# A change to a kernel

A Trainium2 kernel in Tile for eight cores. Each change is traced through the code before it is run; then its result is given, and at the end why.

## The inputs

From the reference program:

~~~python
kernel_name = 'mk_seq_postln_d1_jaxref_r4_66ff6c'
~~~

The reference program's inputs, by name, type and shape, before any split over the cores:

~~~text
L0_attn_hidden_states: bfloat16 [1, 2048, 512]
L0_attn_w_qa: bfloat16 [384, 512]
L0_attn_q_a_ln_w: bfloat16 [384]
L0_attn_w_qb: bfloat16 [3072, 384]
L0_attn_w_kva: bfloat16 [192, 512]
L0_attn_kv_a_ln_w: bfloat16 [128]
L0_attn_w_kvb: bfloat16 [4096, 128]
L0_attn_w_o: bfloat16 [512, 2048]
L0_ffn_weight: bfloat16 [512, 512]
L0_ffn_scale_weight: bfloat16 [512]
L0_ffn_bias: bfloat16 [512]
~~~

## The kernel

This version passes the check below.

~~~python
import numpy as np
import concourse.bass as bass
from concourse import mybir
from concourse.libnrt import PhysicalAddress
from concourse.replica_groups import get_dma_mask_from_physical, logical_to_physical_core_id
F32 = mybir.dt.float32
BF16 = mybir.dt.bfloat16
ACT = mybir.ActivationFunctionType
ALU = mybir.AluOpType
AX = mybir.AxisListType
GROUPS = [list(range(8))]
def input_shard_spec():
    return {}
def _tables():
    import ml_dtypes
    inv_freq = 1.0 / 10000.0 ** (np.arange(0, 64, 2, dtype=np.float32) / 64)
    t = np.arange(2048, dtype=np.float32)
    fr = np.outer(t, inv_freq.astype(np.float32)).astype(np.float32)
    cos, sin = np.cos(fr), np.sin(fr)
    qtab = np.zeros((8, 2, 128, 256), np.float32)
    for i in range(8):
        rows = np.arange(256) * 8 + i
        c, s = cos[rows].T, sin[rows].T
        qtab[i] = np.concatenate([c, c, c, c], axis=0), np.concatenate([s, s, s, s], axis=0)
    r, k = np.arange(128)[:, None] // 16, np.arange(128)[:, None] % 16
    j = np.arange(16)[None, :]
    mask = np.stack([(k < j) | ((k == j) & (r <= i)) for i in range(8)]).astype(np.float32)
    turn = np.zeros((128, 128), np.float32)
    e = np.arange(32)
    for src, dst, sign in ((0, 0, 1), (3, 0, -1), (1, 1, 1), (2, 1, 1), (1, 2, 1), (2, 2, 1), (3, 3, 1), (0, 3, -1)):
        turn[32 * src + e, 32 * dst + e] = sign
    cmn = np.concatenate([np.eye(128), turn], axis=1).astype(ml_dtypes.bfloat16)
    rank = np.broadcast_to(np.arange(8, dtype=np.float32)[:, None, None], (8, 128, 16))
    percore = np.concatenate([mask, rank, qtab[:, 0], qtab[:, 1]], axis=2).astype(ml_dtypes.bfloat16)
    return cmn, percore
def kernel(tc, ins, outs):
    nc = tc.nc
    cmn_np, percore_np = _tables()
    cmn_d = nc.inline_tensor(cmn_np, name="cmntab")
    percore_d = nc.inline_tensor(percore_np, name="coretab")
    x = ins["L0_attn_hidden_states"]
    w_qa, w_qb = ins["L0_attn_w_qa"], ins["L0_attn_w_qb"]
    w_kva, w_kvb, w_o = ins["L0_attn_w_kva"], ins["L0_attn_w_kvb"], ins["L0_attn_w_o"]
    q_ln, kv_ln = ins["L0_attn_q_a_ln_w"], ins["L0_attn_kv_a_ln_w"]
    f_w, f_s, f_b = ins["L0_ffn_weight"], ins["L0_ffn_scale_weight"], ins["L0_ffn_bias"]
    out = outs[0]
    FULL = 4096
    NOK = 8
    LMIN, LMAX = 2.0 ** -60, 2.0 ** 60
    SCALE = 192.0 ** -0.5
    with (
        tc.tile_pool(name="cst", bufs=1) as cst,
        tc.tile_pool(name="wrk", bufs=2) as wrk,
        tc.tile_pool(name="wr1", bufs=1) as wr1,
        tc.tile_pool(name="pp", bufs=3) as pp,
        tc.psum_pool(name="psS", bufs=4) as psS,
        tc.tile_pool(name="pp1", bufs=5) as pp1,
        tc.psum_pool(name="psO", bufs=1) as psO,
        tc.psum_pool(name="psM", bufs=1) as psM,
    ):
        wkva = wr1.tile([128, 2, 512], BF16, name="far")
        cmn = cst.tile([128, 256], BF16, name="cmn")
        ident, turn_m = cmn[:, 0:128], cmn[:, 128:256]
        xq = cst.tile([128, 2, 512], BF16, name="xq")
        wqa = cst.tile([128, 3, 512], BF16, name="wqa")
        ctab = cst.tile([128, 544], BF16, name="ctab")
        mk, rank_col, qcos, qsin = ctab[:, 0:16], ctab[:, 16:17], ctab[:, 32:288], ctab[:, 288:544]
        kvln = cst.tile([128, 1], BF16, name="kvln")
        qln = cst.tile([128, 3], BF16, name="qln")
        wqbn = cst.tile([128, 2, 384], BF16, name="wqbn")
        wqbp = cst.tile([128, 8, 384], BF16, name="wqbp")
        wkb = cst.tile([128, 2, 128], BF16, name="wkb")
        wvl = cst.tile([128, 2, 128], BF16, name="wvl")
        wol = cst.tile([128, 4, 256], BF16, name="wol")
        fw = cst.tile([64, 512], BF16, name="fw")
        fs = cst.tile([64, 1], BF16, name="fs")
        share = cst.tile([128, 1344], BF16, name="share")
        wovl = share[:, 0:1024].rearrange("p (h d) -> p h d", h=2)
        fpay = share[:, 1024:1344].rearrange("p (k o) -> p k o", k=5)
        eps6 = cst.tile([128, 1], F32, name="eps6")
        eps5 = cst.tile([128, 1], F32, name="eps5")
        ones = cst.tile([128, 128], BF16, name="ones")
        warm = cst.tile([128, 512], BF16, name="warm")
        pid = nc.partition_id()
        nc.scalar.dma_start(out=cmn[:], in_=cmn_d[:, :])
        nc.scalar.dma_start(out=wkva[:, 0, :], in_=w_kva[0:128, :])
        nc.scalar.dma_start(out=wkva[0:64, 1, :], in_=w_kva[128:192, :])
        nc.gpsimd.dma_start(out=kvln[:], in_=kv_ln[:].rearrange("(j p) -> p j", p=128))
        nc.gpsimd.dma_start(out=qln[:], in_=q_ln[:].rearrange("(j p) -> p j", p=128))
        xrow = x[0]
        xint = xrow.rearrange("(b p i) d -> i p b d", b=2, p=128, i=8)
        first = nc.sync.dma_start(out=xq[:], in_=xint[bass.ds(pid, 1)].squeeze(0))
        nc.scalar.preload_act_table_set("natural_log_exp_and_others")
        nc.vector.memset(ones[:], 1.0)
        nc.vector.memset(warm[:], 0.0)
        nc.vector.memset(eps6[:], 1e-6)
        zf = cst.tile([128, 1024], BF16, name="zf")
        zfin = cst.tile([128, 8, 512], BF16, name="zfin")
        fl = cst.tile([1, 2], BF16, name="fl")
        flall = cst.tile([1, 8, 2], BF16, name="flall")
        cnt = cst.tile([1, 9], F32, name="cnt")
        nc.vector.memset(fl[:], 0.0)
        nc.vector.memset(fpay[:, 4, :], 0.0)
        nc.gpsimd.memset(zfin[:], 0.0)
        nc.vector.memset(eps5[:], 1e-5)
        wqbe = w_qb[:, :].rearrange("(p e r) q -> e r p q", e=2, r=192)
        wqbi = w_qb[:, :].rearrange("(h i r) q -> i r h q", i=8, r=192)[bass.ds(pid, 1)].squeeze(0)
        wkvbi = w_kvb[:, :].rearrange("(i h r) q -> i r h q", i=8, h=2, r=256)[bass.ds(pid, 1)].squeeze(0)
        wkbi = w_kvb[:, :].rearrange("(h i r) q -> i r h q", i=8, h=2, r=256)[bass.ds(pid, 1)].squeeze(0)
        def load_pe(eng, g):
            ps = slice(2 * g, 2 * g + 4)
            for e in range(2):
                eng.dma_start(out=wqbp[64 * e:64 * e + 64, ps, :], in_=wqbe[e, 128:192, ps, :])
        with tc.issue_after(first.ins):
            nc.sync.dma_start(out=wqbn[:], in_=wqbi[0:128])
            nc.sync.dma_start(out=wkb[:], in_=wkbi[0:128])
            nc.sync.dma_start(out=wqa[:], in_=w_qa[:, :].rearrange("(j p) d -> p j d", p=128))
            nc.sync.dma_start(out=ctab[:], in_=percore_d[bass.ds(pid, 1)].squeeze(0))
            load_pe(nc.sync, 0)
        wt = psS.tile([128, 512], F32, name="S")
        for _ in range(8):
            nc.tensor.matmul(wt[:], lhsT=ones[:], rhs=warm[:], start=True, stop=True)
        def transpose_x(src, name):
            dst = cst.tile([128, 4, 256], BF16, name=name)
            for half in range(2):
                ps = psS.tile([128, 2, 256], BF16, name="S")
                for k in range(2):
                    for b in range(2):
                        c = 2 * half + k
                        nc.tensor.transpose(ps[:, k, b * 128:(b + 1) * 128], src[:, b, c * 128:(c + 1) * 128], ident)
                if half:
                    nc.scalar.copy(dst[:, 2:4], ps[:])
                else:
                    nc.vector.tensor_copy(dst[:, 0:2], ps[:])
            return dst
        wkvaT = cst.tile([128, 4, 192], BF16, name="wkvaT")
        ps = psO.tile([128, 4, 192], BF16, name="oA")
        for k in range(4):
            nc.tensor.transpose(ps[:, k, 0:128], wkva[:, 0, k * 128:(k + 1) * 128], ident)
            nc.tensor.transpose(ps[:, k, 128:192], wkva[0:64, 1, k * 128:(k + 1) * 128], ident[0:64, 0:64])
        nc.vector.tensor_copy(wkvaT[:], ps[:])
        xqT = transpose_x(xq, "xqT")
        wcl = cst.tile([128, 2, 3, 128], BF16, name="wcl")
        for h in range(2):
            ps = psM.tile([128, 3, 128], F32, name="my"[h])
            for j in range(3):
                nc.tensor.matmul(ps[:, j, :], lhsT=wqbn[:, h, j * 128:(j + 1) * 128], rhs=wkb[:, h, :], start=True,
                                 stop=True)
            (nc.vector.tensor_copy if h else nc.scalar.copy)(wcl[:, h], ps[:])
        wqaT = cst.tile([128, 4, 384], BF16, name="wqaT")
        for j in range(3):
            ps = psS.tile([128, 4, 128], BF16, name="S")
            for k in range(4):
                nc.tensor.transpose(ps[:, k, :], wqa[:, j, k * 128:(k + 1) * 128], ident)
            (nc.scalar.copy if j == 1 else nc.vector.tensor_copy)(wqaT[:, :, j * 128:(j + 1) * 128], ps[:])
        lat = psO.tile([128, 256], F32, name="oB")
        kpe = psO.tile([64, 256], F32, name="oA")
        for k in range(4):
            nc.tensor.matmul(lat[:], lhsT=wkvaT[:, k, 0:128], rhs=xqT[:, k, :], start=(k == 0), stop=(k == 3))
        for k in range(4):
            nc.tensor.matmul(kpe[:], lhsT=wkvaT[:, k, 128:192], rhs=xqT[:, k, :], start=(k == 0), stop=(k == 3))
        sqk = wr1.tile([128, 256], BF16, name="sqk")
        nc.scalar.activation(sqk[:], lat[:], ACT.Square)
        ssk = psM.tile([128, 256], F32, name="m")
        pay = cst.tile([128, 512], BF16, name="pay")
        kcs = wr1.tile([128, 256], BF16, name="kcs")
        nc.vector.tensor_mul(kcs[0:64], kpe[:], qcos[0:64])
        nc.vector.tensor_mul(kcs[64:128], kpe[:], qsin[0:64])
        sq = wr1.tile([128, 3, 256], BF16, name="sq")
        cqr = cst.tile([128, 3, 256], BF16, name="cqr")
        for j in range(3):
            cq = psS.tile([128, 256], F32, name="S")
            for k in range(4):
                nc.tensor.matmul(cq[:], lhsT=wqaT[:, k, j * 128:(j + 1) * 128], rhs=xqT[:, k, :],
                                 start=(k == 0), stop=(k == 3))
            nc.scalar.activation(sq[:, j], cq[:], ACT.Square)
            nc.vector.tensor_scalar_mul(cqr[:, j, :], cq[:], qln[:, j:j + 1])
            if j == 0:
                nc.tensor.matmul(ssk[:], lhsT=ones[:], rhs=sqk[:], start=True, stop=True)
                rk = wr1.tile([128, 256], F32, name="rk")
                nc.scalar.activation(rk[:], ssk[:], ACT.Ln, bias=eps6[:], scale=1.0 / 128)
                nc.scalar.activation(rk[:], rk[:], ACT.Exp, scale=-0.5)
            elif j == 1:
                kro = psM.tile([128, 256], F32, name="m")
                nc.tensor.matmul(kro[:], lhsT=turn_m, rhs=kcs[:], start=True, stop=True)
                nc.vector.scalar_tensor_tensor(pay[:, 0:256], lat[:], kvln[:], rk[:], ALU.mult, ALU.mult)
        nc.scalar.copy(pay[:, 256:512], kro[:])
        wp = cst.tile([128, 3, 8, 128], BF16, name="wp")
        turn = [0]
        def bank(shape, dt, hot):
            turn[0] += 1
            names = ("m", "y") if not hot else ("m", "S", "y", "S")
            n = names[turn[0] % len(names)]
            return (psS if n == "S" else psM).tile(shape, dt, name=n)
        def proj_wp(g, hot):
            pt = bank([128, 2, 3, 128], BF16, hot)
            for p in range(2):
                for j in range(3):
                    nc.tensor.transpose(pt[:, p, j], wqbp[:, 2 * g + p, j * 128:(j + 1) * 128], ident)
            (nc.scalar.copy if hot and g else nc.vector.tensor_copy)(wp[:, :, 2 * g:2 * g + 2, :].rearrange("c j p d -> c p j d"), pt[:])
        for g in range(2):
            proj_wp(g, True)
        ssq = psO.tile([128, 256], F32, name="oB")
        for j in range(3):
            nc.tensor.matmul(ssq[:], lhsT=ones[:], rhs=sq[:, j, :], start=(j == 0), stop=(j == 2))
        rq = wr1.tile([128, 256], F32, name="rq")
        nc.scalar.activation(rq[:], ssq[:], ACT.Ln, bias=eps6[:], scale=1.0 / 384)
        nc.scalar.activation(rq[:], rq[:], ACT.Exp, scale=-0.5)
        cqn = cst.tile([128, 3, 256], BF16, name="cqn")
        for j in range(3):
            nc.vector.tensor_mul(cqn[:, j, :], cqr[:, j, :], rq[:])
        nc.vector.tensor_mul(qcos, qcos, rq[:])
        nc.vector.tensor_mul(qsin, qsin, rq[:])
        kvall = wr1.tile([128, 8, 512], BF16, name="Sx")
        keys = cst.tile([128, 2, 16, 128], BF16, name="keys")
        vall = cst.tile([128, 16, 128], BF16, name="vall")
        last_dve = [None]
        def gather_keys(g):
            for rot in range(2):
                src = kvall[:, :, 256 * rot + 64 * g:256 * rot + 64 * g + 64].rearrange("p r (b k) -> p b r k", b=4)
                last_dve[0] = nc.vector.tensor_copy(keys[:, rot, 4 * g:4 * g + 4, :].rearrange("p b (r k) -> p b r k", r=8), src)
        def make_v(g):
            ps = psM.tile([128, 4, 128], BF16, name="my"[g % 2])
            for b in range(4):
                nc.tensor.transpose(ps[:, b, :], keys[:, 0, 4 * g + b, :], ident)
            nc.vector.tensor_copy(vall[:, 4 * g:4 * g + 4, :], ps[:])
        wc = cst.tile([128, 16, 3, 128], BF16, name="wc")
        wcr = wc[:].rearrange("p (h r) j d -> p h r (j d)", h=2)
        wclr = wcl[:].rearrange("p h j d -> p h (j d)")
        with tc.collective(replica_groups=GROUPS, shared_outs=[kvall[:], wc[:]], sems=3) as cc:
            inc0 = cc.remote_dma_broadcast_einops(wcr[:, 0], wclr[:, 0], remote_sem=cc.sems[0], repeat="R p f -> S p R f")
            inc1 = cc.remote_dma_broadcast_einops(kvall[:], pay[:], remote_sem=cc.sems[1], repeat="R p f -> S p R f")
            inc2 = cc.remote_dma_broadcast_einops(wcr[:, 1], wclr[:, 1], remote_sem=cc.sems[2], repeat="R p f -> S p R f")
            with tc.issue_after(cc.last_trigger.ins):
                load_pe(nc.gpsimd, 2)
                nc.gpsimd.dma_start(out=wvl[:], in_=wkvbi[128:256])
                nc.gpsimd.dma_start(
                    out=wol[:],
                    in_=w_o[:, :].rearrange("(t p) (i c) -> i p t c", p=128, i=8)[bass.ds(pid, 1)].squeeze(0),
                )
                mine = f_w[:, :].rearrange("(i o) d -> i o d", i=8)[bass.ds(pid, 1)].squeeze(0)
                nc.gpsimd.dma_start(out=fw[:], in_=mine)
                nc.gpsimd.dma_start(out=fs[:], in_=f_s[:].rearrange("(i o u) -> i o u", i=8, u=1)[bass.ds(pid, 1)].squeeze(0))
                nc.gpsimd.dma_start(out=fpay[1:2, 4, :], in_=f_b[:].rearrange("(i o) -> i o", i=8)[bass.ds(pid, 1)])
            cc.wait_inc(cc.sems[0], inc0, acquire=[wcr[:, 0]])
            cc.wait_inc(cc.sems[1], inc1, acquire=[kvall[:]])
            cc.wait_inc(cc.sems[2], inc2, acquire=[wcr[:, 1]])
        qn = cst.tile([128, 16, 256], BF16, name="qn")
        qp = cst.tile([128, 8, 2, 256], BF16, name="qp")
        qpv = qp[:].rearrange("d p e q -> d (p e) q")
        def proj_qp(g, hot):
            pe = bank([128, 2, 256], F32, hot)
            for p in range(2):
                for j in range(3):
                    nc.tensor.matmul(pe[:, p], lhsT=wp[:, j, 2 * g + p, :], rhs=cqr[:, j, :], start=(j == 0),
                                     stop=(j == 2))
            qe = wrk.tile([128, 2, 256], BF16, name="qe")
            nc.scalar.copy(qe[:], pe[:])
            with tc.issue_after(last_dve[0].ins):
              for e in range(2):
                for d, tab in ((0, qcos), (1, qsin)):
                    nc.vector.tensor_mul(qp[64 * d:64 * d + 64, 2 * g:2 * g + 2, e, :], qe[64 * e:64 * e + 64],
                                         tab[64 * e:64 * e + 64].unsqueeze(1).broadcast_to([64, 2, 256]))
        def proj_qn(h, hot):
            pq = bank([128, 2, 256], F32, hot)
            for e in range(2):
                for j in range(3):
                    nc.tensor.matmul(pq[:, e, :], lhsT=wc[:, h + e, j, :], rhs=cqn[:, j, :], start=(j == 0),
                                     stop=(j == 2))
            (nc.vector.tensor_copy if (h // 2) % 2 and not hot else nc.scalar.copy)(qn[:, h:h + 2, :], pq[:])
        gather_keys(0)
        for g in range(2):
            proj_qp(g, True)
        for h in range(0, 8, 2):
            proj_qn(h, True)
        woT = wr1.tile([128, 2, 512], BF16, name="Pn")
        shared = cst.tile([128, 8, 1344], BF16, name="shared")
        wov = shared[:, :, 0:1024].rearrange("p r (h d) -> p r h d", h=2)
        fwT = shared[:, :, 1024:1344].rearrange("p r (k o) -> p k r o", k=5)
        fws = wr1.tile([64, 512], BF16, name="far")
        fsum = cst.tile([64, 1], F32, name="fsum")
        fsb = cst.tile([64, 1], BF16, name="fsb")
        def wo_t(h):
            ps = bank([128, 512], BF16, False)
            for t in range(4):
                nc.tensor.transpose(ps[:, t * 128:(t + 1) * 128], wol[:, t, h * 128:(h + 1) * 128], ident)
            nc.vector.tensor_copy(woT[:, h, :], ps[:])
        def wov_mm(h):
            ps = bank([128, 512], F32, False)
            nc.tensor.matmul(ps[:], lhsT=wvl[:, h, :], rhs=woT[:, h, :], start=True, stop=True)
            nc.vector.tensor_copy(wovl[:, h, :], ps[:])
        def ffn_t():
            nc.vector.tensor_scalar(fws[:], fw[:], fs[:], 0.0, ALU.mult, ALU.add, accum_out=fsum[:])
            nc.vector.tensor_copy(fsb[:], fsum[:])
            ps = bank([128, 4, 64], BF16, False)
            for k in range(4):
                nc.tensor.transpose(ps[:, k, :], fws[:, k * 128:(k + 1) * 128], ident[0:64, 0:64])
            nc.vector.tensor_copy(fpay[:, 0:4, :], ps[:])
            ps = bank([1, 64], F32, False)
            nc.tensor.matmul(ps[:], lhsT=fsb[:], rhs=ident[0:64, 0:64], start=True, stop=True)
            nc.vector.tensor_copy(fpay[0:1, 4, :], ps[:])
        def share_weights():
            with tc.collective(replica_groups=GROUPS, shared_outs=[shared[:]], sems=1) as cc:
                (recv,) = cc.sems
                inc = cc.remote_dma_broadcast_einops(shared[:], share[:], remote_sem=recv, repeat="R p f -> S p R f")
                cc.wait_inc(recv, inc, acquire=[shared[:]])
        fill = []
        for g in (2, 3):
            fill.append([lambda g=g: proj_wp(g, False)])
            fill.append([lambda g=g: proj_qp(g, False)])
            fill.append([lambda h=4 * g: proj_qn(h, False)])
            fill.append([lambda h=4 * g + 2: proj_qn(h, False)])
        fill.append([lambda: wo_t(0), lambda: wo_t(1)])
        fill.append([lambda: wov_mm(0), lambda: wov_mm(1)])
        fill.append([ffn_t, share_weights])
        acc_t, o_t, oT_t, y_t = {}, {}, {}, {}
        last_mm = [None]
        held = []
        def emit_scores(u):
            pair, quads, kb, t0, t1 = u
            n = len(quads)
            q0 = max(t0, 16 * (kb - 8 * pair))
            qs = slice(128 * pair + q0, 128 * pair + t1)
            if u[:2] == (1, (0, 1)) and kb in (1, 5, 9):
                gather_keys((kb + 3) // 4)
            KT, KP = keys[:, 0, kb, :], keys[:, 1, kb, :]
            Ss = [psS.tile([128, 4, 128], F32, name="S") for _ in quads]
            for S, qd in zip(Ss, quads):
                nc.tensor.matmul(S[:, :, q0:t1], lhsT=KT, rhs=qn[:, 4 * qd:4 * qd + 4, qs], start=True, stop=False)
            for S, qd in zip(Ss, quads):
                last_mm[0] = nc.tensor.matmul(S[:, :, q0:t1], lhsT=KP, rhs=qpv[:, 4 * qd:4 * qd + 4, qs], start=False, stop=True)
            P = (pp if n == 2 else pp1).tile([128, n, 4, 128], BF16, name="P%d" % n)
            for i, S in enumerate(Ss):
                nc.scalar.activation(P[:, i, :, q0:t1], S[:, :, q0:t1], ACT.Exp, scale=SCALE)
            if kb >= 8 * pair:
                Pd = P[:, :, :, q0:q0 + 16].rearrange("p g h q -> p (g h) q")
                nc.vector.tensor_mul(Pd, Pd, mk.unsqueeze(1).broadcast_to([128, 4 * n, 16]))
            return P
        def emit_pv(u, P):
            pair, quads, kb, t0, t1 = u
            n = len(quads)
            q0 = max(t0, 16 * (kb - 8 * pair))
            nkb = 8 * pair + 8
            final = quads == (3,) and pair == 1
            end = kb == 7 if final else kb == nkb - 1
            if u[:2] == (1, (0, 1)) and kb % 4 == 0:
                make_v(kb // 4)
            V = vall[:, kb, :]
            if kb == 0:
                acc_t[u[:2]] = wrk.tile([128, n, 4, 128], BF16, name="acc%d%d" % (n, pair))
                for qd in quads:
                    o_t[pair, qd] = psO.tile([128, 4, 128], F32, name="oB" if pair == 0 or qd == 1 else "oA")
            acc = acc_t[u[:2]]
            if kb == 0:
                last_dve[0] = nc.vector.tensor_copy(acc[:], P[:])
            else:
                last_dve[0] = nc.vector.tensor_add(acc[:, :, :, q0:t1], acc[:, :, :, q0:t1], P[:, :, :, q0:t1])
            for i, qd in enumerate(quads):
                nc.tensor.matmul(o_t[pair, qd][:, :, q0:t1], lhsT=V, rhs=P[:, i, :, q0:t1], start=(kb == 0),
                                 stop=end, skip_group_check=True)
            if end:
                for i, qd in enumerate(quads):
                    held.append(finish_quad(pair, qd, acc[:, i], slice(t0, t1)))
                if not final or t1 == 128:
                    for scale, _ in held:
                        scale()
                    if final:
                        o_proj(1, range(12, 16), last=True)
                        with tc.issue_after(last_mm[0].ins):
                            for _, count in held:
                                count()
                    else:
                        for _, count in held:
                            count()
                    held.clear()
        def o_proj(pair, heads, first=False, last=False, again=False):
            oT = oT_t[pair]
            if pair == 1 and not again:
                if first:
                    y_t[pair] = [psM.tile([128, 256], F32, name="y"), psO.tile([128, 256], F32, name="oB")]
                for c, yh in enumerate(y_t[pair]):
                    cs = slice(256 * c, 256 * c + 256)
                    if first:
                        nc.tensor.matmul(yh[:], lhsT=ident, rhs=xq[:, pair, cs], start=True, stop=False)
                    for h in heads:
                        last_mm[0] = nc.tensor.matmul(yh[:], lhsT=oT[:, h, :], rhs=wov[:, h // 2, h % 2, cs], start=False,
                                                      stop=(last and h == heads[-1]))
                return
            if first:
                y_t[pair] = psM.tile([128, 512], F32, name="m" if again else "y")
                nc.tensor.matmul(y_t[pair][:], lhsT=ident, rhs=xq[:, pair, :], start=True, stop=False)
            for h in heads:
                nc.tensor.matmul(y_t[pair][:], lhsT=oT[:, h, :], rhs=wov[:, h // 2, h % 2, :], start=False,
                                 stop=(last and h == heads[-1]))
        def keep_warm(n, pool=None):
            wt = psS.tile([128, 512], F32, name="S") if pool is None else psO.tile([128, 512], F32, name="oA")
            for _ in range(n):
                nc.tensor.matmul(wt[:], lhsT=ones[:], rhs=warm[:], start=True, stop=True)
        def finish_quad(pair, qd, acc, toks):
            if qd == 0:
                oT_t[pair] = wrk.tile([128, 16, 128], BF16, name="oT")
            oT = oT_t[pair]
            tail = pair == 1 and qd == 3
            ob = o_t[pair, qd]
            if not tail:
                ob = wrk.tile([128, 4, 128], F32, name="ob")
                (nc.vector.tensor_copy if qd % 2 else nc.scalar.copy)(ob[:], o_t[pair, qd][:])
            late = toks.start > 0
            n = toks.stop - toks.start
            lp = psS.tile([128, 4, n], F32, name="S") if tail else psM.tile([128, 4, n], F32, name="m")
            mm = nc.tensor.matmul(lp[:], lhsT=ones[:], rhs=acc[:, :, toks], start=True, stop=True)
            if late:
                with tc.issue_after(mm.ins):
                    keep_warm(8)
            lc = wrk.tile([128, 4, n], F32, name="lc%d" % n)
            ri = wrk.tile([128, 4, n], F32, name="ri%d" % n)
            nc.vector.tensor_scalar(lc[:], lp[:], LMIN, LMAX, ALU.max, ALU.min)
            nc.scalar.activation(ri[:], lc[:], ACT.Ln)
            nc.scalar.activation(ri[:], ri[:], ACT.Exp, scale=-1.0)
            def scale():
                nc.vector.tensor_mul(oT[:, 4 * qd:4 * qd + 4, toks], ob[:, :, toks], ri[:])
            def count():
                bad = wr1.tile([1, 4, n], F32, name="bad%d" % n)
                slot = 8 if late else 4 * pair + qd
                nc.vector.scalar_tensor_tensor(bad[:], lp[0:1], 1.0, lc[0:1], ALU.mult, ALU.is_equal,
                                               accum_out=cnt[:, slot:slot + 1])
            return scale, count
        def exact_attention(pair, oT):
            nk = 1024 * (pair + 1)
            far = wr1.tile([128, 1024], F32, name="far")
            nc.gpsimd.iota(far[:], pattern=[[1, 1024]], base=0, channel_multiplier=-8,
                           allow_small_or_imprecise_dtypes=True)
            rank_f = wrk.tile([128, 1], F32, name="rank_f")
            nc.vector.tensor_copy(rank_f[:], rank_col)
            nc.vector.tensor_scalar(far[:], far[:], rank_f[:], -3.0e38, ALU.is_gt, ALU.mult)
            for h in range(16):
                qs = slice(128 * pair, 128 * pair + 128)
                Sx = wr1.tile([128, 2048], F32, name="Sx")
                for c in range(2 * pair + 2):
                    S = psS.tile([128, 512], F32, name="S")
                    for rot, q in ((0, qn), (1, qpv)):
                        ks = keys[:, rot, 4 * c:4 * c + 4, :].rearrange("p b (r k) -> p b k r", r=8)
                        nc.tensor.matmul(S[:], lhsT=q[:, h, qs], rhs=ks, start=(rot == 0), stop=(rot == 1))
                    dst = Sx[:, 512 * c:512 * c + 512]
                    if c >= 2 * pair:
                        nc.vector.tensor_add(dst, S[:], far[:, 512 * (c - 2 * pair):512 * (c - 2 * pair) + 512])
                    else:
                        nc.vector.tensor_copy(dst, S[:])
                m = wrk.tile([128, 1], F32, name="mx")
                nc.vector.reduce_max(out=m[:], in_=Sx[:, 0:nk], axis=AX.X)
                nc.vector.tensor_scalar_sub(Sx[:, 0:nk], Sx[:, 0:nk], m[:])
                l = wrk.tile([128, 1], F32, name="lx")
                nc.scalar.activation(Sx[:, 0:nk], Sx[:, 0:nk], ACT.Exp, scale=SCALE, accum_out=l[:])
                nc.vector.reciprocal(l[:], l[:])
                Pn = wr1.tile([128, 2048], BF16, name="Pn")
                nc.vector.tensor_scalar_mul(Pn[:, 0:nk].rearrange("p (b r k) -> p b k r", r=8, k=16),
                                            Sx[:, 0:nk].rearrange("p (b k r) -> p b k r", r=8, k=16), l[:])
                o = psS.tile([128, 4, 128], F32, name="S")
                for c in range(nk // 512):
                    tp = psM.tile([128, 4, 128], BF16, name="m")
                    for b in range(4):
                        nc.tensor.transpose(tp[:, b, :], Pn[:, 512 * c + 128 * b:512 * c + 128 * b + 128], ident)
                    PT = wrk.tile([128, 4, 128], BF16, name="PT")
                    nc.vector.tensor_copy(PT[:], tp[:])
                    for b in range(4):
                        kb = 4 * c + b
                        nc.tensor.matmul(o[:, 0, :], lhsT=vall[:, kb, :],
                                         rhs=PT[:, b, :], start=(kb == 0), stop=(kb == nk // 128 - 1))
                nc.vector.tensor_copy(oT[:, h, :], o[:, 0, :])
        def stats(ys):
            n = len(ys)
            st = wrk.tile([128, n, 6], F32, name="bnst%d" % n)
            mv = wrk.tile([128, 2], F32, name="bnmv")
            for i in range(n):
                nc.vector.bn_stats(st[:, i, :], ys[i])
            nc.vector.bn_aggr(mv[:], st[:])
            return mv
        zs = [slice(512, 1024), slice(0, 512)]
        def rest(pair, again=False, tail=False):
            if tail:
                zp = [psM.tile([128, 256], F32, name="m"), psS.tile([128, 256], F32, name="S")]
                ys = [t[:] for t in y_t[pair]]
            else:
                zp = [psS.tile([128, 512], F32, name="S") if again else psM.tile([128, 512], F32, name="m")]
                ys = [y_t[pair][:]]
            w = 512 // len(zp)
            cs = [slice(w * i, w * i + w) for i in range(len(zp))]
            rcs = [slice(w // 64 * i, w // 64 * i + w // 64) for i in range(len(zp))]
            if tail:
                with tc.issue_after(last_mm[0].ins):
                    keep_warm(2, psO)
            yb = wrk.tile([128, 512], BF16, name="x1")
            for y, c in zip(ys, cs):
                nc.scalar.copy(yb[:, c], y)
            x1T = wrk.tile([128, 4, 128], BF16, name="x1T")
            mv = stats(ys)
            for half in range(2):
                ps = (psM if again or not tail else psS).tile([128, 2, 128], BF16, name="S" if tail else "y")
                for k in range(2):
                    nc.tensor.transpose(ps[:, k, :], yb[:, (2 * half + k) * 128:(2 * half + k + 1) * 128], ident)
                (nc.scalar.copy if half == 0 else nc.vector.tensor_copy)(x1T[:, 2 * half:2 * half + 2, :], ps[:])
            for z, c in zip(zp, cs):
                nc.tensor.matmul(z[:], lhsT=ident, rhs=yb[:, c], start=True, stop=False)
            ms = wrk.tile([128, 2], BF16, name="ms")
            e2 = wrk.tile([128, 1], F32, name="e2")
            lv = wrk.tile([128, 1], F32, name="lv")
            nc.vector.tensor_scalar_mul(ms[:, 0:1], mv[:, 0:1], -1.0)
            nc.scalar.activation(lv[:], mv[:, 1:2], ACT.Ln, bias=eps5[:])
            nc.scalar.activation(ms[:, 1:2], lv[:], ACT.Exp, scale=0.5)
            nc.vector.tensor_scalar(e2[:], mv[:, 1:2], 1e-5, 1e-5, ALU.add, ALU.mult)
            mp = psS.tile([2, 128], BF16, name="S") if tail else psM.tile([2, 128], BF16, name="y")
            nc.tensor.transpose(mp[:], ms[:], ident)
            mT = wrk.tile([2, 128], BF16, name="mT")
            nc.vector.tensor_copy(mT[:], mp[:])
            for z, rc in zip(zp, rcs):
                for k in range(4):
                    nc.tensor.matmul(z[:], lhsT=x1T[:, k, :], rhs=fwT[:, k, rc], start=False, stop=False)
                nc.tensor.matmul(z[:], lhsT=mT[:], rhs=fwT[0:2, 4, rc], start=False, stop=True)
            o = zf[:, zs[pair]]
            zv = stats([z[:] for z in zp])
            rs = wrk.tile([128, 1], F32, name="bnrs")
            nc.scalar.activation(rs[:], zv[:, 1:2], ACT.Ln, bias=e2[:])
            nc.scalar.activation(rs[:], rs[:], ACT.Exp, scale=-0.5)
            if tail:
                nb = wrk.tile([128, 1], F32, name="bnnb")
                nc.vector.scalar_tensor_tensor(nb[:], zv[:, 0:1], -1.0, rs[:], ALU.mult, ALU.mult)
                nc.scalar.activation(o[:, 0:256], zp[0][:], ACT.Identity, bias=nb[:], scale=rs[:])
                nc.vector.tensor_scalar(o[:, 256:512], zp[1][:], zv[:, 0:1], rs[:], ALU.subtract, ALU.mult)
            else:
                nc.vector.tensor_scalar(o, zp[0][:], zv[:, 0:1], rs[:], ALU.subtract, ALU.mult)
        def deliver_first():
            zall = wr1.tile([128, 8, 512], BF16, name="Sx")
            with tc.collective(replica_groups=GROUPS, shared_outs=[zall[:]], sems=1) as cc:
                (recv,) = cc.sems
                inc = cc.remote_dma_broadcast_einops(zall[:], zf[:, zs[0]], remote_sem=recv, repeat="R p f -> S p R f")
                cc.wait_inc(recv, inc, acquire=[zall[:]])
            nc.sync.dma_start(out=outp[0], in_=zall[:])
        def share_flags():
            good_f = wrk.tile([1, 1], F32, name="good_f")
            nc.vector.reduce_sum(out=good_f[:], in_=cnt[:], axis=AX.X)
            nc.vector.tensor_single_scalar(fl[:, 0:1], good_f[:], float(FULL), op=ALU.is_equal)
            with tc.collective(replica_groups=GROUPS, shared_outs=[flall[:]], sems=1) as cc:
                (recv,) = cc.sems
                inc = cc.remote_dma_broadcast_einops(flall[:], fl[:], remote_sem=recv, repeat="R p f -> S p R f")
                cc.wait_inc(recv, inc, acquire=[flall[:]])
            h4 = wrk.tile([1, 4, 2], F32, name="h4")
            nc.gpsimd.tensor_add(h4[:], flall[:, 0:4], flall[:, 4:8])
            h2 = wrk.tile([1, 2, 2], F32, name="h2")
            nc.gpsimd.tensor_add(h2[:], h4[:, 0:2], h4[:, 2:4])
            h1 = wrk.tile([1, 2], F32, name="h1")
            nc.gpsimd.tensor_add(h1[:], h2[:, 0], h2[:, 1])
            good = wrk.tile([1, 2], mybir.dt.int32, name="good")
            nc.gpsimd.tensor_copy(good[:], h1[:])
            return good
        def deliver_last(good):
            rv = nc.values_load(good[0:1, 0:1], min_val=0, max_val=8)
            with tc.If(rv < NOK, preferred_fallthrough_block=False):
                for pair in range(2):
                    exact_attention(pair, oT_t[pair])
                    o_proj(pair, range(16), first=True, last=True, again=True)
                    rest(pair, again=True)
                deliver_first()
            with tc.collective(replica_groups=GROUPS, shared_outs=[zfin[:]], sems=4) as cc:
                for arm in tc.SwitchCoreId([mybir.EngineType.Pool], n=128):
                    rank = arm.logical % 8
                    root = PhysicalAddress.from_phys(logical_to_physical_core_id(arm.logical - rank))
                    if rank:
                        for ps, sem in zip(halves, cc.sems):
                            cc.remote_dma(zfin[ps, rank, :], zf[ps, zs[1]], remote_sem=sem, pid=root.pnc,
                                          routing_id=root.rid,
                                          dma_engine_mask=get_dma_mask_from_physical(arm.pa.phys, root.phys))
                    else:
                        cc.wait_entry_barrier(synchronizes=[zfin[:]])
                        n = 0
                        for r in range(1, 8):
                            peer = logical_to_physical_core_id(arm.logical + r)
                            n += bin(get_dma_mask_from_physical(peer, root.phys)).count("1")
                        for ps, sem in zip(halves, cc.sems):
                            cc.wait_inc(sem, n, acquire=[zfin[ps]])
            nc.sync.dma_start(out=outp[1][:, 0, :], in_=zf[:, zs[1]])
            for ps in halves:
                nc.sync.dma_start(out=outp[1][ps, 1:8], in_=zfin[ps, 1:8])
        halves = [slice(32 * i, 32 * i + 32) for i in range(4)]
        outp = out[0].rearrange("(b p i) d -> b p i d", b=2, p=128, i=8)
        units = [(1, (0, 1), kb, 0, 128) for kb in range(16)]
        short = [(0, (qd,), kb, 0, 128) for qd in range(4) for kb in range(8)]
        for kb in range(16):
            units += [(1, (2,), kb, 0, 128)] + short[2 * kb:2 * kb + 2]
        p3 = len(units)
        order = [0, 1, 2, 3, 4, 8, 9, 10, 11, 12, 13, 14, 15]
        units += [(1, (3,), kb, 0, 128) for kb in order]
        units += [(1, (3,), kb, t0, t1) for t0, t1 in ((0, 64), (64, 128)) for kb in (5, 6, 7)]
        after = {
            1: lambda: o_proj(0, range(8), first=True),
            2: lambda: o_proj(0, range(8, 16), last=True),
            3: lambda: (rest(0), deliver_first()),
            7: lambda: o_proj(1, range(6), first=True),
            10: lambda: o_proj(1, range(6, 12)),
        }
        pending = []
        for i, u in enumerate(units):
            pending.append((u, emit_scores(u)))
            while sum(len(v[1]) for v, _ in pending) > 2:
                emit_pv(*pending.pop(0))
            if i < 16 and u[2] >= 4:
                with tc.issue_after(last_mm[0].ins), tc.issue_after(last_dve[0].ins):
                    for _ in range(2):
                        for f in (fill.pop(0) if fill else ()):
                            f()
            if i - p3 in after:
                after[i - p3]()
        for v in pending:
            emit_pv(*v)
        good = share_flags()
        rest(1, tail=True)
        deliver_last(good)
~~~

## The check

Each version is built for the chip and then run in the instruction-level simulator with its race detector on. The run must end, and the outputs must be finite and agree with the reference within bounds. A version can fail by a data race, a semaphore race, a deadlock, NaN or inf, wrong values, a read of memory that it has not written, or a refusal by the build. The simulator fills memory that was never written with NaN and refuses most reads of bytes that still belong to an earlier tile. Tile gives a tile its slot at its first write; tiles of one tag take their slots in the order in which the code first writes them, while other ready work may be reordered; a deadlock over slots is found when the kernel is built.

## Change 1, to the kernel above

~~~diff
--- before.py
+++ after.py
@@ -362,14 +362,12 @@
                 for i, qd in enumerate(quads):
                     held.append(finish_quad(pair, qd, acc[:, i], slice(t0, t1)))
                 if not final or t1 == 128:
-                    for scale, _ in held:
-                        scale()
+                    with tc.issue_after(last_dve[0].ins):
+                        for scale, _ in held:
+                            scale()
                     if final:
                         o_proj(1, range(12, 16), last=True)
-                        with tc.issue_after(last_mm[0].ins):
-                            for _, count in held:
-                                count()
-                    else:
+                    with tc.issue_after(last_dve[0].ins):
                         for _, count in held:
                             count()
                     held.clear()
@@ -414,11 +412,11 @@
                     keep_warm(8)
             lc = wrk.tile([128, 4, n], F32, name="lc%d" % n)
             ri = wrk.tile([128, 4, n], F32, name="ri%d" % n)
-            nc.vector.tensor_scalar(lc[:], lp[:], LMIN, LMAX, ALU.max, ALU.min)
+            last_dve[0] = nc.vector.tensor_scalar(lc[:], lp[:], LMIN, LMAX, ALU.max, ALU.min)
             nc.scalar.activation(ri[:], lc[:], ACT.Ln)
             nc.scalar.activation(ri[:], ri[:], ACT.Exp, scale=-1.0)
             def scale():
-                nc.vector.tensor_mul(oT[:, 4 * qd:4 * qd + 4, toks], ob[:, :, toks], ri[:])
+                last_dve[0] = nc.vector.tensor_mul(oT[:, 4 * qd:4 * qd + 4, toks], ob[:, :, toks], ri[:])
             def count():
                 bad = wr1.tile([1, 4, n], F32, name="bad%d" % n)
                 slot = 8 if late else 4 * pair + qd
@@ -467,11 +465,13 @@
                         nc.tensor.matmul(o[:, 0, :], lhsT=vall[:, kb, :],
                                          rhs=PT[:, b, :], start=(kb == 0), stop=(kb == nk // 128 - 1))
                 nc.vector.tensor_copy(oT[:, h, :], o[:, 0, :])
-        def stats(ys):
+        def stats(ys, srcs=None):
             n = len(ys)
             st = wrk.tile([128, n, 6], F32, name="bnst%d" % n)
             mv = wrk.tile([128, 2], F32, name="bnmv")
             for i in range(n):
+                if srcs:
+                    nc.vector.tensor_copy(ys[i], srcs[i])
                 nc.vector.bn_stats(st[:, i, :], ys[i])
             nc.vector.bn_aggr(mv[:], st[:])
             return mv
@@ -490,10 +490,12 @@
                 with tc.issue_after(last_mm[0].ins):
                     keep_warm(2, psO)
             yb = wrk.tile([128, 512], BF16, name="x1")
-            for y, c in zip(ys, cs):
-                nc.scalar.copy(yb[:, c], y)
             x1T = wrk.tile([128, 4, 128], BF16, name="x1T")
-            mv = stats(ys)
+            if tail:
+                mv = stats([yb[:, c] for c in cs], ys)
+            else:
+                nc.scalar.copy(yb[:], ys[0])
+                mv = stats(ys)
             for half in range(2):
                 ps = (psM if again or not tail else psS).tile([128, 2, 128], BF16, name="S" if tail else "y")
                 for k in range(2):
@@ -515,6 +517,7 @@
             for z, rc in zip(zp, rcs):
                 for k in range(4):
                     nc.tensor.matmul(z[:], lhsT=x1T[:, k, :], rhs=fwT[:, k, rc], start=False, stop=False)
+            for z, rc in zip(zp, rcs):
                 nc.tensor.matmul(z[:], lhsT=mT[:], rhs=fwT[0:2, 4, rc], start=False, stop=True)
             o = zf[:, zs[pair]]
             zv = stats([z[:] for z in zp])
~~~

### Trace

1. The diff, in order.
- Hunk 1 (`emit_pv`): `scale()` calls now run inside `issue_after(last_dve[0].ins)`. `count()` calls, final or not, run inside a second `issue_after(last_dve[0].ins)`. The old `issue_after(last_mm[0].ins)` and the bare `else` branch go. Touched: `held`, `cnt`, `bad%d`, and the lifetime of `lp`.
- Hunk 2 (`finish_quad`): `last_dve[0]` is set to the `lc` clamp, and in `scale()` to the `oT` multiply.
- Hunk 3 (`stats`): new argument `srcs`; an optional `tensor_copy(ys[i], srcs[i])` goes before each `bn_stats`.
- Hunk 4 (`rest`): in the tail, `yb` is filled by VectorE from the two PSUM halves and the statistics are taken from bf16 `yb`; otherwise one ScalarE copy.
- Hunk 5 (`rest`): the `mT` matmuls move to a second loop over `zp`.

2. Hunk 5. `z` for the tail is `psM "m"` and `psS "S"`, two separate banks. Each opens with `lhsT=ident ... start=True`, takes four `x1T` products and then the `mT` product with `stop=True`. Two accumulation groups were already open together, because the identity matmuls for both precede everything. The Trainium skill's PSUM page says a first matmul clears the bits of its own bank only, so the two groups do not disturb each other. Outside the tail there is one `z` and the order is identical. Closed.

3. Hunk 4, non-tail. `zp` has one element, so `w = 512`, `cs = [slice(0, 512)]`, and `nc.scalar.copy(yb[:], ys[0])` writes the same 512 columns as before. `mv = stats(ys)` has `srcs=None`, so nothing else changes. Closed.

4. Hunks 3 and 4, tail. `ys` is `yb[:, 0:256]` and `yb[:, 256:512]`; `srcs` are the two `[128, 256]` F32 PSUM tiles. Each copy has one PSUM input and a bf16 SBUF output, allowed for VectorE. `bn_stats` then reads 256 bf16 columns written by the preceding copy, a dependency that Tile tracks. Do the values drift? The residual into `z` is `yb` itself, so the mean and variance now describe the rounded row rather than the F32 one. The rounding error per element is at most about 0.4 percent relative and averages out over 512 columns, so the change is tiny. `st` stays F32 `[128, 2, 6]`. Both later readers of `yb`, the transposes and the identity matmul, are traced after `stats`. Closed.

5. Hunk 2 by itself. `nc.vector.tensor_scalar` and `nc.vector.tensor_mul` are VectorE instructions, and `last_dve[0]` already holds such results (`nc.vector.tensor_add`). `last_dve` is a list, so the assignment inside the closure `scale()` changes the shared cell. Other readers of `last_dve` are `proj_qp` and the fill block, for `i < 16`. Pending holds at most two quads' worth, so the end of `(1, (0, 1))` at kb = 15 is popped after that, at i = 16 or 17, and `fill` is not run then. Closed.

6. Hunk 1, final quad. The units `(1, (3,), kb, 0, 64)` end at kb 7 and append one entry, without a flush since `t1 == 64`. The units `(64, 128)` append a second, then flush. Both have `tail` true, so `lp` is a `psS "S"` tile with four slots. The two `lp` tiles can be live together. `scale()` waits in issue order for the second `lc`, and `count()` for the second multiply. The second `lp` does not need the first one's slot: between them come three score tiles, released after their `Exp`, and `S` has four slots.

7. Is there a cycle through `S` in that quad? Between the first `lp` and its `count`, the tiles of tag `S` traced are three scores, the second `lp`, and `keep_warm`'s `wt`. The first `lp` holds one slot; the three scores are released after their `Exp`, and the other two tiles can take freed slots. Three free slots circulate without `count`. No cycle here.

8. Hunk 1, the quad pair `(0, 1)` of `pair == 1`. Here `quads == (0, 1)`, so at kb = 15 the loop `for i, qd in enumerate(quads): held.append(finish_quad(...))` calls `finish_quad` twice before any flush. `tail = pair == 1 and qd == 3` is false for both, so `lp` comes from `psM.tile([128, 4, n], F32, name="m")`. `psM` is declared with `bufs=1`. Does the name decide the slot? The PSUM pools add to 4 for `S`, 2 for `oA` and `oB`, and 2 for `m` and `y`: exactly the 8 banks, so tiles named `m` share one slot. Each `lp` is `4 * 128 * 4 = 2048` bytes, a full bank.

9. Accesses to the first tile, `lp0`: written by `nc.tensor.matmul(lp[:], lhsT=ones[:], ...)`, read by the clamp into `lc`, and read again by `count()` in `nc.vector.scalar_tensor_tensor(bad[:], lp[0:1], 1.0, lc[0:1], ...)`. Its slot is released only after all three. The second tile, `lp1`, takes the slot at its own first write, so the matmul of `lp1` needs `count0` finished.

10. How did that work before the change? For this pair `final` is false, so `count0` was traced bare in the `else` branch. It needed only `lp0`, `lc0`, the `bad128` slot and `cnt`. It was therefore ready once `lc0` existed and could be placed before the matmul of `lp1`, although traced after it. That is the reordering of ready work that freed the single `m` slot.

11. With the change, what does `count0` wait on? At entry to the second `with`, `last_dve[0]` is the result of the last `scale()`, which for this pair is `scale1`: `nc.vector.tensor_mul(oT[:, 4:8, toks], ob[:, :, toks], ri[:])`. `issue_after` adds an edge to it from every VectorE instruction traced in the block, so `count0` may issue only after `scale1`. `scale1` reads `ri` of quad 1, made by `Ln` and `Exp` from `lc1`, made by the clamp of `lp1`, made by the matmul into `lp1`.

12. The chain closes: `count0` after `scale1`; `scale1` after `ri1`, `lc1`, and the matmul of `lp1`; that matmul after the release of `lp0` from the one `m` slot; that release after `count0`. Could an edge be absent? The block traces on VectorE and `last_dve[0].ins` is VectorE, so the edge applies. The edge orders issue without a semaphore, but the scheduler must honour it when ordering, and no order satisfies the chain.

13. Could `lp1` use another slot? `psM` has `bufs=1`, and `y` is a different tag. The first `with` alone would be harmless: `scale0` after `lc1` touches `ob` and `ri`, not `lp0`. For the single-quad flushes, `(0, (qd,))` and `(1, (2,))`, `held` has one entry, so `count` after its own `scale` gives no cycle.

14. Ranking. The cycle over the single `m` slot at the end of units `(1, (0, 1))` arises on every schedule and needs no timing, so slot allocation at build time meets it before anything runs. The tail statistics and the split matmul loop showed no fault. The forecast is a deadlock over slots, found when the kernel is built.

Verdict before the run: it deadlocks (chance of passing: 4 in 100).

### Result

The version deadlocked.

~~~text
concourse.bass_interp.DeadlockException: Deadlock detected!
Tile m_754 (needed by I-755, InstMatmult from kernel.py::409) is waiting for a slot of tag 'm' (without tag= or offset=, a tile's tag is its name) of pool 'psM' (bufs=1); all of that tag's slots are held by m_745.
Tile ob_870 (needed by I-871, InstTensorCopy from kernel.py::405) is waiting for a slot of tag 'ob' (without tag= or offset=, a tile's tag is its name) of pool 'wrk' (bufs=2); all of that tag's slots are held by ob_743, ob_752.
Tile oB_896 (needed by I-898, InstMatmult from kernel.py::359) is waiting for a slot of tag 'oB' (without tag= or offset=, a tile's tag is its name) of pool 'psO' (bufs=1); all of that tag's slots are held by oB_789.
Tile P1_933 (needed by I-934, InstActivation from kernel.py::334) is waiting for a slot of tag 'P1' (without tag= or offset=, a tile's tag is its name) of pool 'pp1' (bufs=5); all of that tag's slots are held by P1_864, P1_885, P1_902, P1_910, P1_925.
Tile S_961 (needed by I-962, InstMatmult from kernel.py::329) is waiting for a slot of tag 'S' (without tag= or offset=, a tile's tag is its name) of pool 'psS' (bufs=4); all of that tag's slots are held by S_930, S_938, S_945, S_953.
If the tiles on a line above must be live at the same time, raise bufs= for their tag or give some of them another tag.
Core 0, ins I-758, InstTensorScalarPtr from kernel.py::415 deadlocked waiting for instruction I-755, InstMatmult from kernel.py::409 to complete in instruction I-758
Core 0, ins I-759, InstActivation from kernel.py::416 deadlocked waiting for instruction I-758, InstTensorScalarPtr from kernel.py::415 to complete in instruction I-759
Core 0, ins I-760, InstActivation from kernel.py::417 deadlocked waiting for instruction I-759, InstActivation from kernel.py::416 to complete in instruction I-760
Core 0, ins I-761, InstTensorTensor from kernel.py::419 deadlocked waiting for instruction I-758, InstTensorScalarPtr from kernel.py::415 to start in instruction I-761
[cut]
~~~

## Trying a fix

Steps 8 to 12 found it. The second `lp` is m_754, written by matmul I-755 (line 409); the first is m_745, held until its count. That count waits behind the second scale, I-761, whose printed chain runs through I-758 back to I-755. The message is cut.

~~~diff
--- before.py
+++ after.py
@@ -368,5 +368,9 @@
                     if final:
                         o_proj(1, range(12, 16), last=True)
-                    with tc.issue_after(last_dve[0].ins):
+                    if n == 1:
+                        with tc.issue_after(last_dve[0].ins):
+                            for _, count in held:
+                                count()
+                    else:
                         for _, count in held:
                             count()
~~~

Only the flush of quads `(0, 1)` has `n == 2`; its first count is again ready after its own clamp and can free `m` before the second `lp`. Single-quad flushes keep the order, and the final one has two `lp` tiles among four slots of `S`. All scales keep their edge. What remains is a fault the deadlock hid: the bf16 statistics in the tail, or a slot chain there. Chance of passing: 88 in 100.

The patched version passed the check.

The pass confirms the cure: without the edge on the pair's counts the build finds an order. The patched version was not run on a chip, and the tail hunks were not tested alone. The patch gives up the edge on the pair's two counts; single-quad counts and every scale keep theirs. The try calls I-761 "the second scale", but it is the first `scale()`, traced right after I-760 and waiting for I-758 "to start". The printed lines show neither the second scale nor the count; by the code the second scale depends on I-758 too, through `Ln` and `Exp`, and the count must follow it.

## Why change 1 failed

An edge from the last reader of a tile to an instruction that depends on the next tile of the same one-slot tag leaves no order at all. The single slot comes from `bufs=1` in the code and from the message; the count's own wait is read from the code. In the passing kernel the counts of a non-final flush carried no such edge, so the first could be ordered before the matmul into the second `lp`.

On a chip. The build stops while the instructions are being ordered, so no program exists and nothing reaches a chip.

The trace in hindsight. The forecast was right, and steps 8 to 12 decided it.

Step 6 is false in "between them come three score tiles", and so is step 7 in "three scores". Scores are emitted two units ahead of their PV, so two of the second half's three score tiles are traced before the first `lp`, and only one between it and the second. The rest of step 7's list is right: the second `lp` and the `wt` of `keep_warm(8)` are traced before the first count. Its conclusion stands, with fewer tiles asking for the slots, and the patched version bears it out: it keeps the edge on the counts there and passes.

The result settles the doubt in step 12 about whether such an edge binds: a multiply that only the first `with` ties to the second clamp is printed as waiting for that clamp to start.

To carry over. When an ordering edge is added to the last reader of a tile whose tag has one slot, check whether the instruction it must follow depends on the next tile of that tag.
